# A change to a kernel

A Trainium2 kernel in raw Bass. Each change is traced through the code before it is run; then its result is given, and at the end why.

## The inputs

From the reference program:

~~~python
kernel_name = 'mk_vit_tower_d2_tok_img768_r4_accd10'
~~~

The reference program's inputs, by name, type and shape:

~~~text
x: float32 [4, 3, 224, 224]
L0_tok_conv_w: float32 [192, 3, 4, 4]
L0_tok_conv_b: float32 [192]
L0_tok_k_w: float32 [96, 192]
L0_tok_k_b: float32 [96]
L0_tok_v_w: float32 [96, 192]
L0_tok_v_b: float32 [96]
L0_tok_q_w: float32 [96, 192]
L0_tok_q_b: float32 [96]
L0_tok_proj_w: float32 [192, 96]
L0_tok_proj_b: float32 [192]
L0_attn_Wq: float32 [192, 64]
L0_attn_Wk: float32 [192, 64]
L0_attn_Wv: float32 [192, 192]
L0_attn_Wf: float32 [192, 64]
L0_attn_bf: float32 [64]
L0_attn_Wo: float32 [192, 192]
L0_attn_gamma: float32 [192]
L0_attn_beta: float32 [192]
L0_ffn_w1: float32 [192, 96]
L0_ffn_b1: float32 [96]
L0_ffn_w2: float32 [96, 8]
L0_ffn_b2: float32 [8]
L0_ffn_down_w: float32 [8, 192, 256]
L0_ffn_down_b: float32 [8, 256]
L0_ffn_up_w: float32 [8, 256, 192]
L0_ffn_gamma: float32 [192]
L0_ffn_beta: float32 [192]
L1_attn_w_qkv: float32 [576, 192]
L1_attn_w_proj: float32 [192, 192]
L1_attn_b_proj: float32 [192]
L1_ffn_w_in: float32 [1024, 192]
L1_ffn_g_in: float32 [192]
L1_ffn_w_out: float32 [192, 512]
L1_ffn_g_out: float32 [512]
~~~

## The kernel

This version passes the check below. Parts that the changes do not touch are left out, as marked.

~~~python
from contextlib import ExitStack
import concourse.bass as bass
from concourse import mybir
F32 = mybir.dt.float32
F32R = mybir.dt.float32r
BF16 = mybir.dt.bfloat16
U32 = mybir.dt.uint32
I32 = mybir.dt.int32
ACT = mybir.ActivationFunctionType
ALU = mybir.AluOpType
AX = mybir.AxisListType
B = 4
TOK = 3136
D = 192
KC = 96
T = 112
TPI = TOK // T
NT = B * TPI
CH = 448
TPC = CH // T
CPI = TOK // CH
NC = B * CPI
X1 = 49
LO = 64
XS = LO + X1
# ... lines 26 to 28 left out
HALF = 1664
# ... lines 30 to 38 left out
E = 8
# ... lines 40 to 43 left out
def allocator(nc, ctx, held=None):
    def sb(name, shape, dt=F32):
        return ctx.enter_context(nc.sbuf_tensor(name, shape, dt))
    def ps(name, shape, dt=F32):
        return ctx.enter_context(nc.psum_tensor(name, shape, dt))
# ... lines 49 to 54 left out
def mixer_phase(nc, ins, h, bns, eye, held):
    with ExitStack() as ctx:
        sb, ps, sem = allocator(nc, ctx, held)
# ... lines 58 to 69 left out
        xh = [sb(f"xh_{i}", [XS, HALF], F32R) for i in range(2)]
        xl = [sb(f"xl_{i}", [XS, HALF], F32R) for i in range(2)]
# ... lines 72 to 87 left out
        w_in = sem("w_in")
# ... lines 89 to 111 left out
        dvec = sem("dvec")
        proj_rden = sem("proj_rden")
        stat_out = sem("stat_out")
# ... lines 115 to 340 left out
        def _(dve):
# ... lines 342 to 385 left out
            def take_projected(g, r):
                dve.wait_ge(proj_mm, 2 * g + r + 1)
                two = pmisc[0:T, 0:2 * (D + 1)].rearrange("p (i c) -> p i c", i=2)
# ... lines 389 to 393 left out
            def take_stats(g):
                for q in range(TPC):
                    nc.vector.bn_stats(bns[:, g * TPC + q, :], h[:, g * TPC + q, :]).then_inc(stat_out, 1)
# ... lines 397 to 436 left out
def finish_stats(nc, name, bns, mean, rstd, vtok, eps, held=(), own=None):
    with ExitStack() as ctx:
        sb, ps, sem = allocator(nc, ctx, own)
# ... lines 440 to 442 left out
        done = sem(f"stats_{name}")
# ... lines 444 to 457 left out
        def _(dve):
# ... lines 459 to 471 left out
            def link(ins):
                count[0] = count[0] + 1
                ins.then_inc(done, 1)
                dve.wait_ge(done, count[0])
# ... lines 476 to 478 left out
def attend_route_phase(nc, ins, h, bns, mean, rstd, minus, eye, held, gate, slot, shift, tile_e, tile_r, down,
# ... lines 480 to 492 stand in the diff
        gam = sb("gam", [KC, 2])
        bet = sb("bet", [KC, 2])
        sgn = sb("sgn", [128, 1])
        mask = sb("mask", [T, T])
# ... lines 497 to 504 stand in the diff
        dec = sb("dec2", [128, CH])
# ... lines 506 to 513 left out
        hh = sb("hh2", [T, TPC, D])
# ... lines 515 to 518 left out
        nT = sb("nT2", [KC, 2, CH])
# ... lines 520 to 527 stand in the diff
        agg3 = sb("agg3r", [T, TPC, 2])
        veps3 = sb("veps3r", [T, TPC])
        xr = [sb(f"xr3_{i}", [T, TPC, 256]) for i in range(G3)]
        xrT = sb("xrT3", [KC, 2, CH])
        r1 = sb("r1", [KC + 1, CH])
# ... lines 533 to 536 left out
        both = sb("both3", [T, TPC, 1])
# ... lines 538 to 544 stand in the diff
        row = sb("row3", [T, TPC * 2])
        idx = [sb(f"idx3_{i}", [T, TPC * 2], U32) for i in range(G3)]
# ... lines 547 to 552 left out
        gone = sb("gone3", [1, 64, E])
# ... lines 554 to 560 stand in the diff
        pat = ps("pat2", [T, 512])
# ... lines 562 to 576 stand in the diff
        NR = 7
        def here(g):
# ... lines 579 to 589 stand in the diff
                sp.dma_start(down[:, :, 2 + half, :].bitcast(F32), ins["down"][:, half]).then_inc(down_in[half], 16)
            sp.wait_ge(R["w_ready"], 2)
            for n in range(E - 1):
# ... lines 593 to 599 stand in the diff
                    R["filled"], 16)
            sp.wait_ge(R["filled"], 16 * (2 * E - 1))
        @block.gpsimd
        def _(pool):
            for n, (buf, value) in enumerate(((ones[:], 1.0), (eps5[:], 1e-5), (mhalf[:], -0.5),
                                              (vt[:, :, D:V1], 1.0), (qt[M:128], 0.0), (kt[M:128], 0.0),
                                              (ktok[:, :, M:128], 0.0))):
                nc.gpsimd.memset(buf, value).then_inc(S["w_ready"], 1)
                pool.wait_ge(S["w_ready"], n + 1)
# ... lines 609 to 618 left out
            def factor_route(r):
                if r:
                    pool.wait_ge(R["rstd_out"], r)
                pool.wait_ge(R["agg_out"], r + 1)
                nc.gpsimd.tensor_tensor(veps3[:], agg3[:, :, 1], eps5[:], ALU.add).then_inc(R["veps_out"], 1)
                pool.wait_ge(R["veps_out"], r + 1)
                nc.gpsimd.tensor_tensor(rstd[:, r * TPC:(r + 1) * TPC], veps3[:], mhalf[:], ALU.pow).then_inc(
                    R["rstd_out"], 1)
            def scatter(r, tiles):
                if 0 in tiles:
                    pool.wait_ge(R["idx_out"], r + 1)
                for q in tiles:
                    for k in range(2):
# ... lines 632 to 644 stand in the diff
                    pool.wait_ge(R["high"], 2)
                    pool.wait_ge(S["rst_out"], 2)
                    nc.gpsimd.memset(down[64:128, :, 3, :].bitcast(F32), 0.0).then_inc(R["cleared"], 1)
                    pool.wait_ge(R["cleared"], 1)
            pool.wait_ge(R["split"], 2)
            for i in range(G3):
# ... lines 651 to 657 stand in the diff
            mm.then_inc(S["brow_mm"], 1)
            pe.wait_ge(S["w_ready"], 9)
            for c in range(2):
                mm = pe.matmul(pqk[0:KC, 0:D], ones[0:KC, 0:KC], wo[:, c, :], start=(c == 0), stop=(c == 1))
            mm.then_inc(S["brow_mm"], 1)
            pe.wait_ge(S["w_ready"], 10)
            def transpose_x(g):
                pe.wait_ge(S["xn_ready"], g + 1)
                if here(g - 3):
# ... lines 667 to 689 stand in the diff
                pe.wait_ge(S["qk_out"], g + 1)
# ... lines 691 to 697 left out
            def attend(g, tiles):
# ... lines 699 to 704 left out
                    pe.wait_ge(S["at_out"], g + 1)
# ... lines 706 to 712 stand in the diff
                                   skip_group_check=True)
                    if not (reset and q == 0):
                        mm = pe.matmul(num, qt[:, q * T:(q + 1) * T], snap[:, q, :], start=False, stop=True,
                                       skip_group_check=True)
                if TPC - 1 in tiles:
# ... lines 718 to 726 stand in the diff
                for q in range(TPC):
# ... lines 728 to 745 stand in the diff
                pe.wait_ge(R["rT_out"], r + 1)
                if r:
                    pe.wait_ge(R["lg_out"], r)
                for c in range(2):
                    mm = pe.matmul(prt, w1[:, c, :], xrT[:, c, :], start=(c == 0), stop=(c == 1))
                mm.then_inc(R["r1_mm"], 1)
            def logits(r):
                pe.wait_ge(R["r1_out"], r + 1)
                for q in range(TPC):
                    mm = pe.matmul(plg[:, q * E:(q + 1) * E], r1[:, q * T:(q + 1) * T], w2[:], start=True, stop=True,
                                   skip_group_check=True)
# ... lines 757 to 764 stand in the diff
                pe.matmul(out[:, 1:TPC, :], earlier[:], sel[:, 1:TPC, :], start=False, stop=False, skip_group_check=True)
                for q in range(1, TPC):
                    mm = pe.matmul(out[:, q + 1:TPC + 1, :], one,
                                   sel[:, q:q + 1, :].broadcast_to([T, TPC - q, E]), start=False, stop=(q == TPC - 1),
                                   skip_group_check=True)
                mm.then_inc(R["rank_mm"], 1)
            transpose_x(0)
# ... lines 772 to 785 stand in the diff
                if here(g):
# ... lines 787 to 792 stand in the diff
                    transpose_n(g)
# ... lines 794 to 800 left out
        def _(act):
            nc.scalar.preload_act_table_set("natural_log_exp_and_others")
            act.wait_ge(S["minus_out"], 1)
            def normalise(g):
                if g:
# ... lines 806 to 814 stand in the diff
                    act.wait_ge(scattered[r % G3], 16 * 2 * TPC * (r // G3))
                x = xr[r % G3]
                for q in range(TPC):
                    t = r * TPC + q
                    ac = nc.scalar.activation(x[:, q, 0:D], h[:, t, :], ACT.Identity, bias=minus[:, t:t + 1],
                                              scale=rstd[:, t:t + 1])
                ac.then_inc(R["half_out"], 1)
                act.wait_ge(R["half_out"], r + 1)
# ... lines 823 to 829 stand in the diff
                nc.scalar.activation(r1[0:KC], prt, ACT.Gelu, bias=b1[:]).then_inc(R["r1_out"], 1)
                nc.scalar.preload_act_table_set("natural_log_exp_and_others")
            def take_ex(r):
                act.wait_ge(R["lg_out"], r + 1)
# ... lines 834 to 840 stand in the diff
                act.wait_ge(S["gate_out"], 2 * g + 1)
                nc.scalar.activation(gates[:], gates[:], ACT.Ln, bias=1.0).then_inc(S["gate_out"], 1)
                act.wait_ge(S["elu_in"], g + 1)
                nc.scalar.activation(elu[:], elu[:], ACT.Exp).then_inc(S["elu_out"], 1)
# ... lines 845 to 851 stand in the diff
                nc.scalar.activation(dec[:], cum[:], ACT.Exp, scale=sgn[:]).then_inc(S["dec_out"], 1)
            def keys_out(g):
                act.wait_ge(S["ktr_mm"], g + 1)
# ... lines 855 to 869 stand in the diff
                values_out(0, i)
            decay(0)
            for g in range(NC + 3):
                if here(g - 2):
# ... lines 874 to 880 stand in the diff
                    gate(g + 1)
# ... lines 882 to 894 left out
                if g < 2:
                    high(g)
        @block.vector
# ... lines 898 to 904 stand in the diff
            ts.then_inc(S["w_ready"], 1)
            dve.wait_ge(S["brow_mm"], 1)
            nc.vector.tensor_copy(brow[:], pat[:, 0:D])
            for c in range(2):
                ts = nc.vector.tensor_scalar(wo[:, c, :], wo[:, c, :], gam[:, c:c + 1], None, ALU.mult)
            ts.then_inc(S["w_ready"], 1)
            dve.wait_ge(S["brow_mm"], 2)
            for c in range(2):
# ... lines 913 to 924 stand in the diff
                dve.wait_ge(S["hhc"], 3 * g + 1)
                nc.vector.reciprocal(den[:], den[:]).then_inc(S["hhc"], 1)
                dve.wait_ge(S["hhc"], 3 * g + 2)
                for q in range(TPC):
                    ts = nc.vector.tensor_scalar(hh[:, q, :], two[q // 2][:, q % 2, 0:D], den[:, q, :], None, ALU.mult)
                ts.then_inc(S["hh_out"], 1)
# ... lines 931 to 940 left out
            def gate_in(g):
                dve.wait_ge(S["ff_mm"], g + 1)
                nc.vector.tensor_scalar(gates[:], pff[:, 0:CH], bff[:], ZMIN, ALU.add, ALU.max).then_inc(S["gate_in"], 1)
            def elu_in(g):
                dve.wait_ge(S["qk_mm"], g + 1)
                nc.vector.tensor_scalar(elu[:], pqk[:, 0:CH], 0.0, None, ALU.min).then_inc(S["elu_in"], 1)
            def scan(g):
                dve.wait_ge(S["gate_out"], 2 * g + 2)
                nc.vector.tensor_tensor_scan(cum[:], ones[:], gates[:], 0.0 if g % CPI == 0 else tail[:],
                                             ALU.mult, ALU.subtract).then_inc(S["dvec"], 1)
                if g:
                    sums_aggr(g - 1)
                dve.wait_ge(S["dvec"], 3 * g + 1)
# ... lines 954 to 962 stand in the diff
                nc.vector.tensor_tensor(kt[0:M, :], elu[M:128, :], dec[M:128, :], ALU.mult).then_inc(S["qk_out"], 1)
            def mask_weights(g):
                dve.wait_ge(S["at_mm"], g + 1)
                nc.vector.tensor_tensor(at[:, :, :], pat[:, 0:CH].rearrange("p (q t) -> p q t", q=TPC),
                                        mask[:, :].unsqueeze(1).broadcast_to([T, TPC, T]), ALU.mult).then_inc(S["at_out"], 1)
            def add_out(g):
                dve.wait_ge(S["rst_out"], g + 1)
                for r in range(2):
# ... lines 971 to 977 stand in the diff
                dve.wait_ge(S["h_out"], g + 1)
                hs = h[:, g * TPC:(g + 1) * TPC, :]
                nc.vector.tensor_tensor(hs, hs, brow[:].unsqueeze(1).broadcast_to([T, TPC, D]),
                                        ALU.add).then_inc(S["bias_out"], 1)
            def take_stats(g):
                dve.wait_ge(S["bias_out"], g + 1)
                for q in range(TPC):
                    bs = nc.vector.bn_stats(bns[:, g * TPC + q, :], h[:, g * TPC + q, :])
                bs.then_inc(R["stat_out"], 1)
                dve.wait_ge(R["stat_out"], g + 1)
                for q in range(TPC):
                    ag = nc.vector.bn_aggr(agg3[:, q, :], bns[:, g * TPC + q, :])
                ag.then_inc(R["agg_out"], 1)
            def offset(r):
                dve.wait_ge(R["rstd_out"], r + 1)
                ts = slice(r * TPC, (r + 1) * TPC)
                nc.vector.scalar_tensor_tensor(minus[:, ts], agg3[:, :, 0], -1.0, rstd[:, ts], ALU.mult,
                                               ALU.mult).then_inc(R["off_out"], 1)
            links = [0]
            def link(ins):
                links[0] = links[0] + 1
                ins.then_inc(R["dvec"], 1)
                dve.wait_ge(R["dvec"], links[0])
# ... lines 1001 to 1007 left out
            def choose(r):
                dve.wait_ge(R["ex_out"], r + 1)
                nc.vector.tensor_reduce(total[:, :, 0], ex[:], AX.X, ALU.add)
                for q in range(TPC):
                    mx = nc.vector.max(top[:, q, :], ex[:, q, :])
                link(mx)
                nc.vector.tensor_tensor(both[:], top[:, :, 0:1], top[:, :, 1:2], ALU.add)
                for q in range(TPC):
                    mx = nc.vector.max_index(which[:, q, :], top[:, q, :], ex[:, q, :])
                link(mx)
                link(nc.vector.tensor_tensor(pick[:], number[:].unsqueeze(1).unsqueeze(1).broadcast_to([T, TPC, 2, E]),
                                             which[:, :, 0:2].unsqueeze(3).broadcast_to([T, TPC, 2, E]), ALU.is_equal))
                nc.vector.tensor_tensor(sel[:], pick[:, :, 0, :], pick[:, :, 1, :], ALU.add).then_inc(R["sel_out"], 1)
            def share(r):
                link(nc.vector.scalar_tensor_tensor(both[:], total[:], 1e-8, both[:], ALU.mult, ALU.add))
# ... lines 1023 to 1033 stand in the diff
                link(nc.vector.tensor_copy(slot[:, r * 2 * TPC:(r + 1) * 2 * TPC], row[:]))
            def split_low(half):
                rows = slice(0, 64 if half == 1 else 128)
                dve.wait_ge(R["high"], half + 1)
                lo = down[rows, :, 2 + half, :]
                nc.vector.tensor_tensor(lo, lo.bitcast(F32), down[rows, :, half, :].bitcast(F32),
                                        ALU.subtract).then_inc(R["split"], 1)
            def map_tiles():
                nc.vector.tensor_copy(fill[:], run[0:1]).then_inc(R["map_out"], 1)
                nc.vector.tensor_tensor(count[:], run[:], region[:], ALU.subtract)
                K = TOK * B // CH
                link(nc.vector.tensor_scalar(bound[:], steps[:, 0:K], float(CH), None, ALU.mult))
                link(nc.vector.tensor_tensor(more[:], count[:].unsqueeze(2).broadcast_to([T, E, K]),
                                             bound[:].unsqueeze(1).broadcast_to([T, E, K]), ALU.is_gt))
                link(nc.vector.tensor_reduce(need[:], more[:], AX.X, ALU.add))
                link(nc.vector.tensor_tensor_scan(cumul[:], ones[0:T, 0:E], need[:], 0.0, ALU.mult, ALU.add))
                link(nc.vector.tensor_tensor(past[:], cumul[0:1].unsqueeze(1).broadcast_to([1, 64, E]),
                                             steps[0:1].unsqueeze(2).broadcast_to([1, 64, E]), ALU.is_le))
                link(nc.vector.tensor_tensor(gone[:], past[:], need[0:1].unsqueeze(1).broadcast_to([1, 64, E]), ALU.mult))
                link(nc.vector.tensor_reduce(which_e[:], past[:], AX.X, ALU.add))
                link(nc.vector.tensor_reduce(gone_t[:], gone[:], AX.X, ALU.add))
                nc.vector.tensor_scalar(tile_e[:], which_e[:], float(E - 1), None, ALU.min).then_inc(R["map_out"], 1)
                link(nc.vector.tensor_tensor(gone_t[:], steps[0:1], gone_t[:], ALU.subtract))
                link(nc.vector.tensor_scalar(which_e[:], which_e[:], float(REGION), None, ALU.mult))
                nc.vector.scalar_tensor_tensor(tile_r[:], gone_t[:], float(CH), which_e[:], ALU.mult,
# ... lines 1059 to 1106 stand in the diff
        rows_in = nc.dram_tensor("rows_in", [ROWS, 256], F32, kind="Internal").ap()
        rows_out = nc.dram_tensor("rows_out", [NTILE * CH, D], F32, kind="Internal").ap()
        gate = sb("gate3", [T, NT, 2])
# ... lines 1110 to 1123 left out
def tile_phase(nc, ins, eye, down, slot, place, shift, tile_e, tile_r, rows_in, rows_out, held):
    with ExitStack() as ctx:
        sb, ps, sem = allocator(nc, ctx)
# ... lines 1127 to 1139 left out
        ptr = ps("ptr3b", [128, 2, 512])
        pz = [ps(f"pz{m}", [128, 512]) for m in range(2)]
        py = [ps(f"py3_{i}", [T, 2, 512]) for i in range(2)]
        names = ("w_in", "xtr_mm", "xT_out", "xL_out", "down_mm", "z_out", "zl_out", "up_mm", "y_out", "dvec", "high", "split")
        S = {n: sem(f"{n}_3b") for n in names}
# ... lines 1145 to 1149 left out
        def tiles(eng, tile):
# ... lines 1151 to 1195 left out
        def _(pe):
# ... lines 1197 to 1206 left out
            def down_product(t, i, n):
                pe.wait_ge(wd_in[i], 16 * (n + 1))
                pe.wait_ge(S["xL_out"], t + 1)
                for m in range(2):
                    if not isinstance(t, int) or t > 0:
                        pe.wait_ge(S["z_out"], 2 * t - 1 + m)
                    cols = slice(m * 128, (m + 1) * 128)
                    steps_ = ((0, xth[i][:, 0, :]), (0, xtl[i][:]), (2, xth[i][:, 0, :]),
# ... lines 1215 to 1247 left out
            def take_x(t, i):
                act.wait_ge(S["xtr_mm"], t + 1)
                if not isinstance(t, int) or t >= 2:
                    act.wait_ge(S["down_mm"], 2 * t - 2)
                nc.scalar.copy(xth[i][:, :, :], ptr[:, :, 0:CH]).then_inc(S["xT_out"], 1)
# ... lines 1253 to 1309 left out
                def link(ins):
                    step[0] = step[0] + 1
                    ins.then_inc(S["dvec"], 1)
                    dve.wait_ge(S["dvec"], step[0])
# ... lines 1314 to 1345 left out
        sb, ps, sem = allocator(nc, ctx)
        gam = sb("gam3", [T, D])
# ... lines 1348 to 1364 left out
        wh = sb("wh4", [128, 2, 2 * D], F32R)
        wl = sb("wl4", [128, 2, 2 * D], F32R)
# ... lines 1367 to 1369 left out
        xn = [sb(f"xn4_{i}", [T, TPC, 256]) for i in range(2)]
        xTA = sb("xTA4", [128, RING, CH])
        xTB = sb("xTB4", [RB + 1, RING, CH])
        xh = sb("xh4", [128, 2, CH], F32R)
        xl = sb("xl4", [128, CH], F32R)
# ... lines 1375 to 1385 left out
        ptr = ps("ptr4", [128, 2, 512])
        pqk = [ps(f"pqk4_{i}", [128, 512]) for i in range(2)]
# ... lines 1388 to 1394 left out
        S = {n: sem(f"{n}_4") for n in names}
# ... lines 1396 to 1399 left out
        def here(g):
            return 0 <= g < NC
# ... lines 1402 to 1425 left out
                nc.gpsimd.tensor_tensor(veps[:], agg[:, :, 1], eps5[:], ALU.add).then_inc(S["veps_out"], 1)
# ... lines 1427 to 1469 left out
            def q_and_k(g, b, c):
                for m in range(3):
                    if m == 0:
                        pe.wait_ge(S["xL_out"], g + 1)
                    if m == 0 and g:
                        pe.wait_ge(S["a_sum"], 2 * g)
                    elif m == 1 and g:
                        pe.wait_ge(S["b_sum"], g)
                        if b and c <= 2:
                            pe.wait_ge(S[("t2_out", "m1_out", "wi_out")[c]], b)
                    elif m == 2:
                        pe.wait_ge(S["a_sum"], 2 * g + 1)
                    cols = slice(m * 128, (m + 1) * 128)
                    steps = ((wh[:, 0, cols], xh[:, 0, :]), (wh[:, 0, cols], xl[:]), (wl[:, 0, cols], xh[:, 0, :]),
                             (wh[:, 1, cols], xh[:, 1, :]), (wl[:, 1, cols], xh[:, 1, :]))
                    for n, (w, x) in enumerate(steps):
                        mm = pe.matmul(pqk[m % 2][:, 0:CH], w, x, start=(n == 0), stop=(n == 4))
                    mm.then_inc(S["qk_mm"], 1)
# ... lines 1488 to 1650 left out
            def offset(g):
                dve.wait_ge(S["rst_out"], g + 1)
                nc.vector.scalar_tensor_tensor(off[:], agg[:, :, 0], -1.0, rst[:], ALU.mult,
                                               ALU.mult).then_inc(S["off_out"], 1)
# ... lines 1655 to 1697 left out
            def link(ins):
                links[0] = links[0] + 1
                ins.then_inc(S["dvec"], 1)
                dve.wait_ge(S["dvec"], links[0])
# ... lines 1702 to 1735 left out
                    nc.vector.tensor_copy(wh[:, :, dst], wT[:, :, src]).then_inc(S["split"], 1)
# ... lines 1737 to 1790 left out
        sb, ps, sem = allocator(nc, ctx)
# ... lines 1792 to 1797 left out
        ones = sb("ones5", [128, 128])
# ... lines 1799 to 1807 left out
        xr = sb("xr5", [T, TPC, D])
        xq = sb("xq5", [T, TPC, D], BF16)
        xT = sb("xT5", [KC, 2, CH], BF16)
# ... lines 1811 to 1835 left out
        S = {n: sem(f"{n}_5") for n in names}
# ... lines 1837 to 1939 left out
            def take_x(g):
                act.wait_ge(S["xtr_mm"], g + 1)
                nc.scalar.copy(xT[:, :, :], pxt[:, :, :]).then_inc(S["xT_out"], 1)
# ... lines 1943 to 1996 left out
            def link(ins):
                step[0] = step[0] + 1
                ins.then_inc(S["dvec"], 1)
                dve.wait_ge(S["dvec"], step[0])
# ... lines 2001 to 2007 left out
            nc.vector.tensor_tensor(fac[:], fac[:], rstd[:], ALU.mult).then_inc(S["w_ready"], 1)
# ... lines 2009 to 2022 left out
            nc.vector.tensor_scalar(winq[:], win[:], -1.0, None, ALU.max).then_inc(S["w_ready"], 1)
            link(nc.vector.tensor_scalar(wout[:], wout[:], wsc[:, 3:4], MAGIC, ALU.mult, ALU.add))
            link(nc.vector.tensor_scalar(wout[:], wout[:], MAGIC, 1.0, ALU.subtract, ALU.min))
            nc.vector.tensor_scalar(woutq[:], wout[:], -1.0, None, ALU.max).then_inc(S["w_ready"], 1)
# ... lines 2027 to 2116 left out
def vit_tower(nc, ins, out):
    with ExitStack() as ctx:
        sb, ps, sem = allocator(nc, ctx)
        h = sb("h", [T, NT, D])
        bns = sb("bns", [T, NT, 6])
        eye = sb("eye", [128, 128])
# ... lines 2123 to 2125 left out
        minus = sb("minus", [T, NT])
# ... lines 2127 to 2133 left out
def kernel(**inputs):
# ... lines 2135 to 2138 left out
    lay = {}
# ... lines 2140 to 2161 left out
    e48 = np.zeros((1, 128), np.float32)
    e48[0, 48] = e48[0, LO + 48] = 1.0
    lay["e48"] = e48
# ... lines 2165 to 2174 stand in the diff
    lay["sgn"] = np.repeat(np.float32([1.0, -1.0]), 64)[:, None]
    lay["mask"] = np.triu(np.ones((T, T), np.float32))
    E = 8
    def parts(w):
# ... lines 2179 to 2184 stand in the diff
    lay["up"] = f["L0_ffn_up_w"].reshape(E, 2, 128, D).transpose(2, 0, 1, 3)
    lay["gam3"] = np.broadcast_to(f["L0_ffn_gamma"], (T, D))
    lay["bet3"] = np.broadcast_to(f["L0_ffn_beta"], (T, D))
    lay["before"] = np.triu(np.ones((T, T), np.float32), 1)
    lay["number"] = np.broadcast_to(np.arange(E, dtype=np.float32), (T, E))
# ... lines 2190 to 2201 left out
    arrays, ins = {}, {}
# ... lines 2203 to 2205 left out
        ins[name] = nc.dram_tensor(f"in_{name}", a.shape, mybir.dt.from_np(a.dtype), kind="ExternalInput").ap()
# ... lines 2207 to 2210 left out
~~~

## The check

Each version is built for the chip and then run in the instruction-level simulator with its race detector on. The run must end, and the outputs must be finite and agree with the reference within bounds. A version can fail by a data race, a semaphore race, a deadlock, NaN or inf, wrong values, a read of memory that it has not written, or a refusal by the build. The simulator fills memory that was never written with NaN and refuses most reads of bytes that still belong to an earlier tile.

## Change 1, to the kernel above

~~~diff
--- before.py
+++ after.py
@@ -480,13 +480,14 @@
                        rows_in, scattered):
     M = 64
     V1 = D + 1
+    VS = D + 2
     G3 = 3
     with ExitStack() as ctx:
         sb, ps, sem = allocator(nc, ctx, held)
-        wqk = sb("wqk", [KC, 2, 128])
-        wff = sb("wff", [KC, 2, 128])
+        wxh = sb("wxh2", [128, 2, 256 + D], F32R)
+        wxl = sb("wxl2", [128, 2, 256 + D], F32R)
+        wx = sb("wx2", [128, 2, 256 + D])
         bff = sb("bff", [128, 1])
-        wv = sb("wv", [KC, 2, D])
         wo = sb("wo", [KC, 2, D])
         betb = sb("betb", [KC, 2, T])
         brow = sb("brow2", [T, D])
@@ -497,8 +498,9 @@
         ones = sb("ones_scan", [128, CH])
         eps5 = sb("eps5", [T, TPC])
         mhalf = sb("mhalf4", [T, TPC])
-        xn = sb("xn2", [T, TPC, D])
-        xT = sb("xT2", [KC, 2, CH])
+        xn = sb("xn2", [T, TPC, 256])
+        xh = sb("xh2", [128, 2, CH], F32R)
+        xl = sb("xl2", [128, CH], F32R)
         gates = sb("gate2", [128, CH])
         elu = sb("elu2", [128, CH])
         cum = sb("cum2", [128, CH])
@@ -520,8 +522,10 @@
         w1 = sb("w1_3", [KC, 2, KC])
         b1 = sb("b1_3", [KC, 1])
         w2 = sb("w2_3", [KC + 1, E])
-        earlier = sb("before3", [T, T])
+        earlier = sb("before3", [T, T], F32R)
+        all_rows = sb("ones3", [T, T], F32R)
         number = sb("number3", [T, E])
+        before = sb("before_in3", [T, T])
         region = sb("region3", [T, E])
         steps = sb("steps3", [T, 64])
         zero = sb("zero3", [T, TPC * 256])
@@ -538,7 +542,7 @@
         top = sb("top3", [T, TPC, E])
         which = sb("which3", [T, TPC, E], U32)
         pick = sb("pick3", [T, TPC, 2, E])
-        sel = sb("sel3", [T, TPC, E])
+        sel = sb("sel3", [T, TPC, E], F32R)
         run = sb("run3", [T, E])
         pos = sb("pos3", [T, TPC, E])
         spot = sb("spot3", [T, TPC, 2, E])
@@ -554,7 +558,7 @@
         which_e = sb("which_e3", [1, 64])
         gone_t = sb("gone_t3", [1, 64])
         fill = sb("fill3", [1, E], I32)
-        ptr = ps("ptr2", [KC, 2, 512])
+        ptr = ps("ptr2", [128, 2, 512])
         pqk = ps("pqk2", [128, 512])
         pff = ps("pff2", [128, 512])
         pvo = ps("pvo2", [T, 2, 512])
@@ -562,15 +566,15 @@
         pst = ps("pst2", [128, 512])
         prt = pat[0:KC, 0:CH]
         plg = pat[:, CH:CH + TPC * E]
-        prk = pqk[0:T, 0:(TPC + 1) * E]
-        names = ("w_in", "w_ready", "brow_mm", "minus_out", "xn_ready", "xtr_mm", "xT_out", "qk_mm", "ff_mm", "v_mm",
+        prk = ptr[0:T, 0, CH:CH + (TPC + 1) * E]
+        names = ("w_in", "w_ready", "brow_mm", "minus_out", "xn_ready", "xtr_mm", "xn_half", "xH_out", "xL_out", "wx_in", "wx_high", "wx_low", "qk_mm", "ff_mm", "v_mm",
                  "v_out", "bias_out", "ntr_mm", "nT_out", "wo_mm", "h_out", "gate_in", "gate_out", "elu_in", "elu_out",
                  "cum_out", "dec_out", "qk_out", "ktr_mm", "ktok_out", "at_mm", "at_out", "st_mm", "snap_out",
                  "num_mm", "hhc", "hh_out", "agg_out", "rst_out", "dvec", "poolc")
         S = {n: sem(f"{n}_2") for n in names}
-        route_names = ("w_in", "w_ready", "down_in", "high", "split", "cleared", "stat_out", "agg_out", "veps_out", "rstd_out", "off_out",
+        route_names = ("w_in", "w_ready", "down_in", "high", "split", "cleared", "ranks_ready", "stat_out", "agg_out", "veps_out", "rstd_out", "off_out",
                        "half_out", "xr_ready", "rtr_mm", "rT_out", "r1_mm", "r1_out", "lg_mm", "mx_out", "lg_out",
-                       "ex_out", "sel_out", "rank_mm", "rank_out", "idx_out", "dvec", "map_out", "filled")
+                       "ex_out", "sel_out", "rank_mm", "pos_out", "rank_out", "idx_out", "dvec", "map_out", "filled")
         R = {n: sem(f"{n}_3") for n in route_names}
         down_in = [sem(f"down_in{i}_3") for i in range(2)]
         block = ctx.enter_context(nc.Block())
@@ -579,11 +583,12 @@
             return 0 <= g < NC
         @block.sync
         def _(sp):
-            for dst, name in ((wqk, "wqk"), (wff, "wff"), (bff, "bff"), (wv, "wv"), (gam, "gam2"),
+            sp.dma_start(wx[:], ins["wx"]).then_inc(S["wx_in"], 16)
+            for dst, name in ((bff, "bff"), (gam, "gam2"),
                               (bet, "bet2"), (sgn, "sgn"), (mask, "mask")):
                 sp.dma_start(dst[:], ins[name]).then_inc(S["w_in"], 16)
             sp.dma_start(wo[:], ins["wo2"]).then_inc(S["w_in"], 16)
-            for dst, name in ((w1[:], "w1"), (b1[:], "b1"), (w2[:], "w2"), (earlier[:], "before"),
+            for dst, name in ((w1[:], "w1"), (b1[:], "b1"), (w2[:], "w2"), (before[:], "before"),
                               (number[:], "number"), (region[:], "region"), (steps[:], "steps")):
                 sp.dma_start(dst, ins[name]).then_inc(R["w_in"], 16)
             for half in range(2):
@@ -593,7 +598,7 @@
                 r0 = E * REGION + n * CH
                 sp.dma_start(rows_in[r0:r0 + CH].rearrange("(p q) d -> p (q d)", p=T), zero[:]).then_inc(
                     R["filled"], 16)
-            sp.wait_ge(R["map_out"], 3)
+            sp.wait_ge(R["map_out"], 1)
             for e in range(E):
                 r0 = sp.value_load(fill[0:1, e:e + 1], min_val=0, max_val=ROWS - CH)
                 sp.dma_start(rows_in[bass.ds(r0, CH)].rearrange("(p q) d -> p (q d)", p=T), zero[:]).then_inc(
@@ -632,13 +637,13 @@
                         nc.gpsimd.indirect_dma_start(
                             rows_in, bass.IndirectOffsetOnAxis(ap=idx[r % G3][:, 2 * q + k:2 * q + k + 1], axis=0),
                             xr[r % G3][:, q, :], None).then_inc(scattered[r % G3], 16)
-            for g in range(NC + 3):
-                if here(g - 3):
-                    scatter(g - 3, (0, 1))
+            for g in range(NC + 4):
+                if here(g - 4):
+                    scatter(g - 4, (0, 1))
                 if here(g - 1):
                     factor_route(g - 1)
-                if here(g - 3):
-                    scatter(g - 3, (2, 3))
+                if here(g - 4):
+                    scatter(g - 4, (2, 3))
                 if here(g):
                     factor(g)
                 if g == 1:
@@ -651,7 +656,7 @@
                 pool.wait_ge(scattered[i], 16 * 2 * TPC * len(range(i, NC, G3)))
         @block.tensor
         def _(pe):
-            pe.wait_ge(S["w_in"], 16 * 9)
+            pe.wait_ge(S["w_in"], 16 * 6)
             pe.wait_ge(S["w_ready"], 8)
             for c in range(2):
                 mm = pe.matmul(pat[:, 0:D], betb[:, c, :], wo[:, c, :], start=(c == 0), stop=(c == 1))
@@ -667,23 +672,29 @@
                     pe.wait_ge(R["rT_out"], g - 2)
                 for q in range(TPC):
                     for c in range(2):
-                        mm = pe.transpose(ptr[:, c, q * T:(q + 1) * T], xn[:, q, c * KC:(c + 1) * KC], eye[0:T, 0:T])
+                        mm = pe.transpose(ptr[:, c, q * T:(q + 1) * T], xn[:, q, c * 128:(c + 1) * 128], eye[0:T, 0:T])
                 mm.then_inc(S["xtr_mm"], 1)
             def project(g):
-                pe.wait_ge(S["xT_out"], g + 1)
-                if here(g - 4):
-                    pe.wait_ge(R["rank_out"], g - 3)
-                for dst, w, done in ((pff, wff, "ff_mm"), (pqk, wqk, "qk_mm")):
-                    for c in range(2):
-                        mm = pe.matmul(dst[:, 0:CH], w[:, c, :], xT[:, c, :], start=(c == 0), stop=(c == 1))
+                pe.wait_ge(S["xL_out"], g + 1)
+                if g == 0:
+                    pe.wait_ge(S["wx_low"], 1)
+                for dst, cols, done in ((pff, slice(128, 256), "ff_mm"), (pqk, slice(0, 128), "qk_mm")):
+                    steps_ = ((wxh[:, 0, cols], xh[:, 0, :]), (wxh[:, 0, cols], xl[:]), (wxl[:, 0, cols], xh[:, 0, :]),
+                              (wxh[:, 1, cols], xh[:, 1, :]), (wxl[:, 1, cols], xh[:, 1, :]))
+                    for n, (w, x) in enumerate(steps_):
+                        mm = pe.matmul(dst[:, 0:CH], w, x, start=(n == 0), stop=(n == 4))
                     mm.then_inc(S[done], 1)
             def values(g):
                 if g:
                     pe.wait_ge(S["hh_out"], g)
-                for q in range(TPC):
-                    for c in range(2):
-                        mm = pe.matmul(pvo[:, q // 2, (q % 2) * V1:(q % 2) * V1 + D], xT[:, c, q * T:(q + 1) * T],
-                                       wv[:, c, :], start=(c == 0), stop=(c == 1), skip_group_check=True)
+                wh, wl = wxh[:, :, 256:256 + D], wxl[:, :, 256:256 + D]
+                for q in range(TPC):
+                    ts = slice(q * T, (q + 1) * T)
+                    steps_ = ((xh[:, 0, ts], wh[:, 0]), (xh[:, 0, ts], wl[:, 0]), (xl[:, ts], wh[:, 0]),
+                              (xh[:, 1, ts], wh[:, 1]), (xh[:, 1, ts], wl[:, 1]))
+                    for n, (x, w) in enumerate(steps_):
+                        mm = pe.matmul(pvo[:, q // 2, (q % 2) * VS:(q % 2) * VS + D], x, w,
+                                       start=(n == 0), stop=(n == 4), skip_group_check=True)
                     if q % 2 == 1:
                         mm.then_inc(S["v_mm"], 1)
             def weights(g):
@@ -706,7 +717,7 @@
                 for q in tiles:
                     if g or q:
                         pe.wait_ge(S["snap_out"], g * TPC + q)
-                    num = pvo[:, q // 2, (q % 2) * V1:(q % 2 + 1) * V1]
+                    num = pvo[:, q // 2, (q % 2) * VS:(q % 2) * VS + V1]
                     pe.matmul(pst[:, 0:V1], ktok[:, q, :], vt[:, q, :], start=(reset and q == 0), stop=True,
                               skip_group_check=True).then_inc(S["st_mm"], 1)
                     mm = pe.matmul(num, at[:, q, :], vt[:, q, :], start=True, stop=(reset and q == 0),
@@ -718,9 +729,11 @@
                     mm.then_inc(S["num_mm"], 1)
             def transpose_n(g):
                 pe.wait_ge(S["hh_out"], g + 1)
+                if here(g - 3):
+                    pe.wait_ge(R["rank_out"], g - 2)
                 for q in range(TPC):
                     for c in range(2):
-                        mm = pe.transpose(ptr[:, c, q * T:(q + 1) * T], hh[:, q, c * KC:(c + 1) * KC], eye[0:T, 0:T])
+                        mm = pe.transpose(ptr[0:KC, c, q * T:(q + 1) * T], hh[:, q, c * KC:(c + 1) * KC], eye[0:T, 0:T])
                 mm.then_inc(S["ntr_mm"], 1)
             def wo_out(g):
                 pe.wait_ge(S["nT_out"], g + 1)
@@ -728,18 +741,20 @@
                     if q % 2 == 0 and g + 1 < NC:
                         pe.wait_ge(S["v_out"], 2 * g + 3 + q // 2)
                     for c in range(2):
-                        mm = pe.matmul(pvo[:, q // 2, (q % 2) * V1:(q % 2) * V1 + D], nT[:, c, q * T:(q + 1) * T],
+                        mm = pe.matmul(pvo[:, q // 2, (q % 2) * VS:(q % 2) * VS + D], nT[:, c, q * T:(q + 1) * T],
                                        wo[:, c, :], start=(c == 0), stop=(c == 1), skip_group_check=True)
                     if q % 2 == 1:
                         mm.then_inc(S["wo_mm"], 1)
             def transpose_r(r):
                 pe.wait_ge(R["xr_ready"], r + 1)
                 pe.wait_ge(S["nT_out"], min(r + 2, NC))
+                if r >= 2:
+                    pe.wait_ge(R["rank_out"], r - 1)
                 if r:
                     pe.wait_ge(R["rT_out"], r)
                 for q in range(TPC):
                     for c in range(2):
-                        mm = pe.transpose(ptr[:, c, q * T:(q + 1) * T], xr[r % G3][:, q, c * KC:(c + 1) * KC],
+                        mm = pe.transpose(ptr[0:KC, c, q * T:(q + 1) * T], xr[r % G3][:, q, c * KC:(c + 1) * KC],
                                           eye[0:T, 0:T])
                 mm.then_inc(R["rtr_mm"], 1)
             def router(r):
@@ -757,8 +772,12 @@
                 mm.then_inc(R["lg_mm"], 1)
             def rank(r):
                 pe.wait_ge(R["sel_out"], r + 1)
+                if here(r + 4):
+                    pe.wait_ge(S["xL_out"], r + 5)
+                if here(r + 1):
+                    pe.wait_ge(R["rT_out"], r + 2)
                 out = prk.rearrange("p (q e) -> p q e", e=E)
-                one = ones[0:T, 0:T]
+                one = all_rows[:]
                 pe.matmul(out[:, 0:1, :], earlier[:], sel[:, 0:1, :], start=True, stop=True, skip_group_check=True)
                 pe.matmul(out[:, 1:TPC + 1, :], one, sel[:, 0:1, :].broadcast_to([T, TPC, E]), start=True, stop=False,
                           skip_group_check=True)
@@ -772,14 +791,12 @@
             project(0)
             values(0)
             pe.wait_ge(R["w_in"], 16 * NR)
+            pe.wait_ge(R["ranks_ready"], 1)
             for g in range(NC + 3):
                 if here(g - 2):
                     transpose_r(g - 2)
                 if here(g):
                     weights(g)
-                if here(g - 3):
-                    rank(g - 3)
-                if here(g):
                     attend(g, (0, 1))
                 if here(g + 1):
                     transpose_x(g + 1)
@@ -787,6 +804,8 @@
                     attend(g, (2, 3))
                 if here(g - 2):
                     router(g - 2)
+                if here(g - 3):
+                    rank(g - 3)
                 if here(g + 1):
                     project(g + 1)
                 if here(g):
@@ -806,9 +825,11 @@
                     act.wait_ge(S["xtr_mm"], g)
                 for q in range(TPC):
                     t = g * TPC + q
-                    ac = nc.scalar.activation(xn[:, q, :], h[:, t, :], ACT.Identity, bias=minus[:, t:t + 1],
+                    ac = nc.scalar.activation(xn[:, q, 0:D], h[:, t, :], ACT.Identity, bias=minus[:, t:t + 1],
                                               scale=rstd[:, t:t + 1])
-                ac.then_inc(S["xn_ready"], 1)
+                ac.then_inc(S["xn_half"], 1)
+                act.wait_ge(S["xn_half"], g + 1)
+                nc.scalar.copy(xn[:, :, D:256], xn[:, :, 128:D]).then_inc(S["xn_ready"], 1)
             def normalise_route(r):
                 act.wait_ge(R["off_out"], r + 1)
                 if r >= G3:
@@ -823,7 +844,7 @@
                 nc.scalar.copy(x[:, :, D:256], x[:, :, 128:D]).then_inc(R["xr_ready"], 1)
             def take_r(r):
                 act.wait_ge(R["rtr_mm"], r + 1)
-                nc.scalar.copy(xrT[:, :, :], ptr[:, :, 0:CH]).then_inc(R["rT_out"], 1)
+                nc.scalar.copy(xrT[:, :, :], ptr[0:KC, :, 0:CH]).then_inc(R["rT_out"], 1)
             def take_hidden(r):
                 nc.scalar.preload_act_table(ACT.Gelu)
                 act.wait_ge(R["r1_mm"], r + 1)
@@ -834,7 +855,7 @@
                 nc.scalar.activation(ex[:], lg[:], ACT.Exp).then_inc(R["ex_out"], 1)
             def take_n(g):
                 act.wait_ge(S["ntr_mm"], g + 1)
-                nc.scalar.copy(nT[:, :, :], ptr[:, :, 0:CH]).then_inc(S["nT_out"], 1)
+                nc.scalar.copy(nT[:, :, :], ptr[0:KC, :, 0:CH]).then_inc(S["nT_out"], 1)
             def gate(g):
                 act.wait_ge(S["gate_in"], g + 1)
                 nc.scalar.activation(gates[:], gates[:], ACT.Exp, scale=-1.0).then_inc(S["gate_out"], 1)
@@ -845,7 +866,7 @@
             def values_out(g, i):
                 act.wait_ge(S["v_mm"], 2 * g + i + 1)
                 nc.scalar.copy(vt[:, 2 * i:2 * i + 2, 0:D],
-                               pvo[:, i, 0:2 * V1].rearrange("p (q v) -> p q v", q=2)[:, :, 0:D]).then_inc(
+                               pvo[:, i, 0:2 * VS].rearrange("p (q v) -> p q v", q=2)[:, :, 0:D]).then_inc(
                                    S["v_out"], 1)
             def decay(g):
                 act.wait_ge(S["cum_out"], g + 1)
@@ -855,15 +876,21 @@
                 nc.scalar.copy(ktok[:, :, 0:M],
                                pff[0:T, 0:TPC * 128].rearrange("p (q m) -> p q m", q=TPC)[:, :, 0:M]).then_inc(
                     S["ktok_out"], 1)
-            def states(g):
-                for q in range(TPC):
+            def high_x(g):
+                act.wait_ge(S["xtr_mm"], g + 1)
+                nc.scalar.copy(xh[:, :, :], ptr[:, :, 0:CH]).then_inc(S["xH_out"], 1)
+            def states(g, tiles):
+                for q in tiles:
                     act.wait_ge(S["st_mm"], g * TPC + q + 1)
                     nc.scalar.copy(snap[:, (q + 1) % TPC, :], pst[:, 0:V1]).then_inc(S["snap_out"], 1)
             def high(half):
                 act.wait_ge(down_in[half], 16)
                 nc.scalar.copy(down[:, :, half, :], down[:, :, 2 + half, :].bitcast(F32)).then_inc(R["high"], 1)
             normalise(0)
+            act.wait_ge(S["wx_in"], 16)
+            nc.scalar.copy(wxh[:], wx[:]).then_inc(S["wx_high"], 1)
             act.wait_ge(S["w_ready"], 10)
+            high_x(0)
             normalise(1)
             gate(0)
             for i in range(2):
@@ -874,7 +901,11 @@
                     take_r(g - 2)
                 if here(g):
                     keys_out(g)
-                    states(g)
+                    states(g, (0, 1, 2))
+                if here(g + 1):
+                    high_x(g + 1)
+                if here(g):
+                    states(g, (3,))
                 if here(g - 2):
                     take_hidden(g - 2)
                 if here(g + 1):
@@ -898,7 +929,7 @@
         def _(dve):
             nc.vector.scalar_tensor_tensor(minus[:], mean[:], -1.0, rstd[:], ALU.mult, ALU.mult).then_inc(
                 S["minus_out"], 1)
-            dve.wait_ge(S["w_in"], 16 * 9)
+            dve.wait_ge(S["w_in"], 16 * 6)
             dve.wait_ge(S["w_ready"], 7)
             for c in range(2):
                 ts = nc.vector.tensor_scalar(betb[:, c, :], ones[0:KC, 0:T], bet[:, c:c + 1], None, ALU.mult)
@@ -913,12 +944,14 @@
                 ts = nc.vector.scalar_tensor_tensor(wo[:, c, :], pqk[0:KC, 0:D], -1.0 / D, wo[:, c, :],
                                                     ALU.mult, ALU.add)
             ts.then_inc(S["w_ready"], 1)
-            def take_x(g):
-                dve.wait_ge(S["xtr_mm"], g + 1)
-                nc.vector.tensor_copy(xT[:, :, :], ptr[:, :, 0:CH]).then_inc(S["xT_out"], 1)
+            def low_x(g):
+                dve.wait_ge(S["xH_out"], g + 1)
+                nc.vector.tensor_tensor(xl[:], ptr[:, 0, 0:CH], xh[:, 0, :].bitcast(F32), ALU.subtract)
+                nc.vector.tensor_tensor(xh[64:128, 1, :], ptr[64:128, 1, 0:CH], xh[64:128, 1, :].bitcast(F32),
+                                        ALU.subtract).then_inc(S["xL_out"], 1)
             def sums_out(g):
                 dve.wait_ge(S["num_mm"], g + 1)
-                two = [pvo[:, i, 0:2 * V1].rearrange("p (q v) -> p q v", q=2) for i in range(2)]
+                two = [pvo[:, i, 0:2 * VS].rearrange("p (q v) -> p q v", q=2) for i in range(2)]
                 for i in range(2):
                     ts = nc.vector.tensor_scalar(den[:, 2 * i:2 * i + 2, :], two[i][:, :, D:V1], 1e-6, None, ALU.add)
                 ts.then_inc(S["hhc"], 1)
@@ -954,9 +987,10 @@
                 nc.vector.tensor_copy(tail[:], cum[:, CH - 1:CH]).then_inc(S["dvec"], 1)
                 dve.wait_ge(S["dvec"], 3 * g + 2)
                 nc.vector.tensor_scalar(cum[:], cum[:], -20.0, 20.0, ALU.max, ALU.min).then_inc(S["cum_out"], 1)
-            def q_and_k(g):
+            def elu_out(g):
                 dve.wait_ge(S["elu_out"], g + 1)
                 nc.vector.scalar_tensor_tensor(elu[:], pqk[:, 0:CH], 0.0, elu[:], ALU.max, ALU.add).then_inc(S["dvec"], 1)
+            def q_and_k(g):
                 dve.wait_ge(S["dvec"], 3 * g + 3)
                 dve.wait_ge(S["dec_out"], g + 1)
                 nc.vector.scalar_tensor_tensor(qt[0:M, :], elu[0:M, :], M ** -0.5, dec[0:M, :], ALU.mult, ALU.mult)
@@ -971,7 +1005,7 @@
                     dve.wait_ge(S["wo_mm"], 2 * g + r + 1)
                     for i in range(2):
                         hs = h[:, g * TPC + 2 * r + i, :]
-                        tt = nc.vector.scalar_tensor_tensor(hs, pvo[:, r, i * V1:i * V1 + D],
+                        tt = nc.vector.scalar_tensor_tensor(hs, pvo[:, r, i * VS:i * VS + D],
                                                             rst[:, 2 * r + i:2 * r + i + 1], hs, ALU.mult, ALU.add)
                 tt.then_inc(S["h_out"], 1)
             def add_bias(g):
@@ -1023,11 +1057,13 @@
                 link(nc.vector.reciprocal(both[:], both[:]))
                 nc.vector.tensor_tensor(gate[:, r * TPC:(r + 1) * TPC, :], top[:, :, 0:2],
                                         both[:].broadcast_to([T, TPC, 2]), ALU.mult)
+            def take_rank(r):
+                dve.wait_ge(R["rank_mm"], r + 1)
+                nc.vector.tensor_tensor(pos[:], prk[:, 0:TPC * E].rearrange("p (q e) -> p q e", e=E),
+                                        run[:].unsqueeze(1).broadcast_to([T, TPC, E]), ALU.add).then_inc(R["pos_out"], 1)
+                dve.wait_ge(R["pos_out"], r + 1)
+                nc.vector.tensor_tensor(run[:], prk[:, TPC * E:(TPC + 1) * E], run[:], ALU.add).then_inc(R["rank_out"], 1)
             def places(r):
-                dve.wait_ge(R["rank_mm"], r + 1)
-                link(nc.vector.tensor_tensor(pos[:], prk[:, 0:TPC * E].rearrange("p (q e) -> p q e", e=E),
-                                             run[:].unsqueeze(1).broadcast_to([T, TPC, E]), ALU.add))
-                nc.vector.tensor_tensor(run[:], prk[:, TPC * E:(TPC + 1) * E], run[:], ALU.add).then_inc(R["rank_out"], 1)
                 link(nc.vector.tensor_tensor(spot[:], pick[:], pos[:].unsqueeze(2).broadcast_to([T, TPC, 2, E]), ALU.mult))
                 link(nc.vector.tensor_reduce(row[:], spot[:].rearrange("p q k e -> p (q k) e"), AX.X, ALU.add))
                 nc.vector.tensor_copy(idx[r % G3][:], row[:]).then_inc(R["idx_out"], 1)
@@ -1059,48 +1095,63 @@
                                                ALU.add).then_inc(R["map_out"], 1)
                 nc.vector.tensor_scalar(shift[:, 1:E], need[:, 0:E - 1], float(CH), float(REGION), ALU.mult,
                                         ALU.subtract)
-            take_x(0)
+            dve.wait_ge(S["wx_high"], 1)
+            nc.vector.tensor_tensor(wxl[:, 0], wx[:, 0], wxh[:, 0].bitcast(F32), ALU.subtract)
+            nc.vector.tensor_tensor(wxl[64:128, 1], wxh[64:128, 1].bitcast(F32), wxh[64:128, 1].bitcast(F32), ALU.subtract)
+            nc.vector.tensor_tensor(wxl[0:64, 1], wx[0:64, 1], wxh[0:64, 1].bitcast(F32),
+                                    ALU.subtract).then_inc(S["wx_low"], 1)
+            low_x(0)
             gate_in(0)
             elu_in(0)
             scan(0)
+            elu_out(0)
             q_and_k(0)
             dve.wait_ge(R["w_in"], 16 * NR)
             nc.vector.tensor_copy(run[:], region[:])
+            nc.vector.tensor_copy(earlier[:], before[:])
+            nc.vector.tensor_copy(all_rows[:], ones[0:T, 0:T]).then_inc(R["ranks_ready"], 1)
             for g in range(NC + 3):
                 if here(g):
                     mask_weights(g)
                 if here(g - 1):
                     add_bias(g - 1)
+                    take_stats(g - 1)
                 if here(g - 3):
-                    places(g - 3)
-                    share(g - 3)
-                if here(g - 1):
-                    take_stats(g - 1)
+                    choose(g - 3)
                 if here(g + 1):
-                    take_x(g + 1)
+                    low_x(g + 1)
                 if here(g):
                     sums_out(g)
+                if here(g - 3):
+                    take_rank(g - 3)
+                if not here(g + 1) and here(g - 3):
+                    places(g - 3)
+                if g == NC + 2:
+                    map_tiles()
+                if here(g + 1):
+                    gate_in(g + 1)
+                if here(g):
                     sums_stats(g)
                 if here(g + 1):
-                    gate_in(g + 1)
                     elu_in(g + 1)
-                if here(g - 1):
-                    offset(g - 1)
-                if here(g + 1):
                     scan(g + 1)
+                    elu_out(g + 1)
                 elif here(g):
                     sums_aggr(g)
                 if here(g - 2):
                     softmax_head(g - 2)
+                if here(g - 1):
+                    offset(g - 1)
                 if here(g + 1):
                     q_and_k(g + 1)
+                if here(g + 1) and here(g - 3):
+                    places(g - 3)
+                if here(g - 3):
+                    share(g - 3)
                 if here(g):
                     add_out(g)
-                if here(g - 2):
-                    choose(g - 2)
                 if g < 2:
                     split_low(g)
-            map_tiles()
 def expert_phases(nc, ins, h, bns, mean, rstd, minus, eye, held, scattered):
     with ExitStack() as ctx:
         sb, ps, sem = allocator(nc, ctx)
@@ -2165,10 +2216,7 @@
     lay["eye"] = np.eye(128, dtype=np.float32)
     def pieces(w, n=2):
         return w.reshape(n, w.shape[0] // n, -1).transpose(1, 0, 2)
-    lay["wqk"] = pieces(np.concatenate([f["L0_attn_Wq"], f["L0_attn_Wk"]], 1))
-    lay["wff"] = pieces(np.concatenate([f["L0_attn_Wf"], f["L0_attn_Wf"]], 1))
     lay["bff"] = np.concatenate([f["L0_attn_bf"], f["L0_attn_bf"]])[:, None]
-    lay["wv"] = pieces(f["L0_attn_Wv"])
     lay["wo2"] = pieces(f["L0_attn_Wo"])
     lay["gam2"] = f["L0_attn_gamma"].reshape(2, KC).T
     lay["bet2"] = f["L0_attn_beta"].reshape(2, KC).T
@@ -2179,6 +2227,8 @@
         return np.stack([w[0:128], np.concatenate([w[128:D], w[128:D]], 0)], 1)
     lay["w1"] = pieces(f["L0_ffn_w1"])
     lay["b1"] = f["L0_ffn_b1"][:, None]
+    lay["wx"] = parts(np.concatenate([f["L0_attn_Wq"], f["L0_attn_Wk"], f["L0_attn_Wf"], f["L0_attn_Wf"],
+                                      f["L0_attn_Wv"]], 1))
     lay["w2"] = np.concatenate([f["L0_ffn_w2"], f["L0_ffn_b2"][None]], 0)
     lay["down"] = parts(f["L0_ffn_down_w"].transpose(1, 0, 2).reshape(D, E * 256)).reshape(128, 2, E, 256)
     lay["downb"] = f["L0_ffn_down_b"].reshape(E * 2, 128).T
~~~

### Trace

1. The hunks, in order.
- Allocation: `VS = 194`; `wqk`, `wff`, `wv` give way to `wxh`, `wxl` (F32R) and `wx`, each [128, 2, 448].
- `xn` widens to 256; `xT` gives way to `xh`, `xl` (F32R).
- `earlier`, `sel` become F32R; `all_rows`, `before` are new.
- `ptr` takes 128 partitions; `prk` moves from `pqk` to `ptr[0:T, 0, 448:488]`; new semaphores.
- SP: `wx` load on `wx_in`; fewer `w_in` loads; the `map_out` wait falls from 3 to 1.
- Pool: scatter lags by 4, loop of NC + 4.
- PE: `w_in` 96; 128-column transposes; five-matmul groups in `project` and `values`; `pvo` stride VS; new waits in `transpose_n`, `transpose_r`, `rank`; `rank` moves after `router`.
- ACT: `xn_half`, `high_x`, `wxh` copy, split `states`.
- DVE: `low_x`, `wxl`, `elu_out`, `take_rank`, reordered loop, `map_tiles` moved inside.
- Host: `lay["wx"]`.

2. Counts. `w_in` now has bff, gam, bet, sgn, mask, wo: six loads, 96, matching `16 * 6` on PE and DVE. `R["w_in"]` keeps 7 loads. `S["dvec"]` still gains three per chunk: two in `scan`, one in `elu_out`, which precedes `q_and_k` and its wait for `3 * g + 3`. SP reads only `fill`, whose copy is the first `map_out` increment, so 1 suffices for the SP reads.

3. Values of the split. After `high_x` and `low_x`, `xh[:, 1]` holds the high part of features 128..191 in rows 0..63 and the low part in rows 64..127, since `normalise` copies `xn[:, :, 128:D]` into `D:256`. `parts` duplicates `w[128:D]`, and `wxl[64:128, 1]` is `wxh - wxh = 0`. The five steps give hi·hi, lo·hi and hi·lo for both halves. In `pvo`, 2·194 = 388 columns fit a bank of 512, and the output offset 194 is even. `high_x` overwriting `xh` waits on `xtr_mm` g+1, issued on PE after `project(g-1)`; the place of `values` in the loop is left out.

4. Banks. `ptr` is [128, 2, 512] fp32, so `ptr[:, 0]` is one bank and `prk` shares it with every `c = 0` transpose output (columns 0..447). The Trainium skill, "PSUM — Partial Sum Buffer", states that two engines on one bank and quadrant collide even at disjoint columns, reads against reads included. Every user of bank 0 must therefore be ordered against `rank(r)` on PE and the two reads in `take_rank(r)` on DVE. Both sit in iteration g = r + 3.

5. `rank(r)` against earlier readers. It waits `xL_out >= r + 5`, which is `low_x(g+1)`, itself behind `xH_out`, so `high_x(g+1)` is covered. It waits `rT_out >= r + 2`, which is `take_r(g-2)`. For `take_n(g-1)`: `transpose_r(g-2)` earlier in the iteration waits `nT_out >= min(g, NC)`. At r = 24 (g = 27) `here(28)` fails and `xL_out` is skipped; `low_x(27)` was awaited by `rank(23)` with value 28. These readers are all ordered before the write.

6. PE writers after `take_rank(r)`. `transpose_n(g)` waits `rank_out >= g - 2`, the last read of `take_rank(g-3)`. `transpose_r(r)` waits `rank_out >= r - 1`; in iteration g+1, r = g-1, value g-2 again. For g+1 = 29, `transpose_r(27)` waits 26, `take_rank(25)` of iteration 28. `transpose_x(g+2)` follows `transpose_r(g-1)` on PE. `rank(r+1)` waits `sel_out >= r + 2`, from `choose(r+1)`, later on DVE than `take_rank(r)`. ACT readers `take_n(g)` and `take_r` wait on those transposes, so they follow `take_rank`. No read overlaps a read here.

7. `transpose_x(g+1)` against `low_x(g)` and `take_n(g-1)`: `project(g)` waited `xL_out >= g+1` earlier on PE; `transpose_r(g-2)` covers `nT_out` from g = 2. Lines between 665 and 672 show only the `rT_out` wait; at g = 1 the `nT_out` cover comes from `wo_out(0)`, whose place is left out. `transpose_n(g)` follows `project(g+1)` and its `xL_out` wait.

8. Accumulation in `rank`. The second matmul has `start=True` and clears the bank's bits; columns 456..487 are then set and added to. Column group 0 was finished before. Transposed data stays, since only bits are cleared. Output offset 448 and inner run 8 are even.

9. The removed wait in `project`, `rank_out >= g - 3`. Did it also guard `pqk` and `pff` against DVE reads? `project(g+1)` waits `xL_out >= g + 2`, from `low_x(g+1)`, issued on DVE after `elu_in(g)`, `elu_out(g)` and `gate_in(g)`; `q_and_k(g)` waited for `elu_out` to complete. The `keys_out(g)` read of `pff` precedes `high_x(g+1)` on ACT.

10. Deadlock. Iteration g on PE: `rank(g-3)` needs `choose(g-3)` and `low_x(g+1)`. `choose` needs `take_ex(g-3)` from the prior iteration, before `high_x(g+1)` or in left-out lines. `low_x(g+1)` needs `high_x(g+1)`, after `states(g, (0,1,2))`, which needs `st_mm` of q = 2, issued after a wait for `snap_out` of q = 1. PE issues `transpose_x(g+1)` before `attend(g, (2, 3))`. DVE `sums_out(g)` needs `num_mm`, before `rank`; `take_rank` needs `rank_mm`, before `project(g+1)`, which `gate_in(g+1)` needs. Pool at iteration g needs `places(g-4)` from DVE iteration g-1, and `take_stats(g-1)`. No cycle shows in the printed lines; part of the ACT order is left out.

11. Same-engine DVE hazards. The Trainium skill, "VectorE: DVE Perf Modes", warns that the drain does not protect a read after a write on one engine. `places(r)` reads `pos` after the `pos_out` wait. `share(r)` reads `both`, `total` from `choose(r)` behind links. `take_stats` waits `bias_out`. `agg3` is rewritten in `take_stats(g)` after `offset(g-1)` waited `rstd_out`. The first `low_x` write to `xl` carries no increment, but the next DVE op does.

12. `map_tiles` at g = 30. Previously `places(27)` wrote `run` (increment `rank_out`), then several `link` waits followed before `map_tiles` read it. Now `take_rank(27)` writes `run`, `not here(31) and here(27)` calls `places(27)`, whose `link` waits on later DVE ops come before `tensor_copy(fill[:], run[0:1])`. The queue is FIFO and the linked ops come after the write, so the read is covered as before. At middle trips the `pos` op reads `run` many waits after its write. `take_rank(0)` reads `run` from `region`, behind `ranks_ready` via `rank_mm`.

13. New names. `earlier`, `all_rows` are written by DVE after `R["w_in"]`; PE waits `ranks_ready`. `wx` is read by DVE behind `wx_high`. F32R operands are all written by engine ops with F32R outputs. The `low_x` second op has one PSUM and one SBUF input, both at partition 64. SBUF grows by about 10.5 KiB for the `wx` trio less 3.5 KiB removed, plus about 3.6 KiB; the total cannot be formed.

14. Forecast. No certain fault was found. The riskiest access is `prk` sharing bank 0 of `ptr`, closed by `pe.wait_ge(R["rank_out"], g - 2)`, `r - 1`, and the `xL_out` and `rT_out` waits in `rank`. Remaining risks are space, F32R operand rules and the left-out ACT order. A pass is expected.

Verdict before the run: it passes the check (chance of passing: 62 in 100).

### Result

The version failed with a data race.

~~~text
RaceCondition: Single-core race (core 0)
WRITE(top3) without proper synchronization with prior op READ(top3) which is DVE instruction #2878, but this WRITE is only synchronized with DVE instructions through #2877.
Prior Instruction I-13148 : DVE TensorTensor wait:S[dvec_3]>=208 out=[dt.float32@gate3_set+200:[[224, 112], [1, 8]]] in=[dt.float32@top3_set:[[32, 112], [8, 4], [1, 2]], dt.float32@both3_set:[[4, 112], [1, 4], [0, 2]]] op=AluOpType.mult 
Current Instruction I-13151 : DVE Max out=[dt.float32@top3_set:[[32, 112], [1, 8]]] in=[dt.float32@ex_set:[[32, 112], [1, 8]]] 
~~~

## Trying a fix

The prior read is the last op of `share`: `gate3_set+200` is 8r with r = 25, so it runs at g = 28. It is DVE #2878, issued after the wait for `dvec_3` at 208, and carries no increment. The racing write is `nc.vector.max` into `top` in `choose(26)`, at g = 29. Until g = 28, `add_bias(g - 1)` and `take_stats(g - 1)` wait on later DVE work first; at g = 29 and 30 both are skipped, and `add_out` is gone too. `ex_out` traces to `softmax_head(26)`, ahead of `share(25)`. Moving `choose(g - 3)` into the next iteration set this off. The gate multiply must be complete before `top` is overwritten. Linking it inside `share` supplies that for both `choose(26)` and `choose(27)`; `total` and `both` are already covered by links.

~~~diff
--- before.py
+++ after.py
@@ -1056,6 +1056,6 @@
                 link(nc.vector.scalar_tensor_tensor(both[:], total[:], 1e-8, both[:], ALU.mult, ALU.add))
                 link(nc.vector.reciprocal(both[:], both[:]))
-                nc.vector.tensor_tensor(gate[:, r * TPC:(r + 1) * TPC, :], top[:, :, 0:2],
-                                        both[:].broadcast_to([T, TPC, 2]), ALU.mult)
+                link(nc.vector.tensor_tensor(gate[:, r * TPC:(r + 1) * TPC, :], top[:, :, 0:2],
+                                             both[:].broadcast_to([T, TPC, 2]), ALU.mult))
             def take_rank(r):
                 dve.wait_ge(R["rank_mm"], r + 1)
~~~

The gate multiply now increments `R["dvec"]` and DVE waits for it, so no later `max` can overwrite `top` early. `link` counts its own increments, so later waits shift along with it, and no space or new cross-engine wait is added. The run had already reached the tail, so most steady-state ordering held. What remains is a fault in the last two iterations, in `map_tiles`, in a later phase or in the values; a pass is likely. Chance of passing: 85 in 100.

The patched version passed the check.

The run confirms that the gate op's missing order was the whole failure in this check; the patched version was not run on a chip. The patch cures the fault: DVE waits for the op before `choose` rewrites `top`. It adds the wait on every trip, though only the pairs at g = 28/29 and 29/30 lacked cover. The text before the run blames the move of `choose(g - 3)` into the next iteration; the move of `share(g - 3)` behind `softmax_head(g - 2)` is what took the cover away. No part of the change is undone, and the printed code shows no second place to mend.

## Why change 1 failed

The deciding rule comes from the message: a DVE write after a DVE read of the same bytes needs a wait or an explicit drain that covers the read.

Before the change, each trip ran `share(g - 3)`, then `softmax_head(g - 2)`, then `choose(g - 2)`. `take_ex` on ACT waits for `lg_out`, likely raised by `softmax_head` in left-out lines, so `ex_out` then also covered the gate op ahead of it, at g = 29 too. The Trainium skill, "VectorE: DVE Perf Modes", measures a read after a write on one engine, so harm from this write after a read on a chip is unsettled.

The trace in hindsight. Step 11 stopped short. It says "`share(r)` reads `both`, `total` from `choose(r)` behind links" and tests `share` only for reads after writes. It omits the third source, `top`, and never asks what orders the next `choose` after the unlinked gate op. Step 1 noted the "reordered loop", yet no step listed the DVE order from `share` to the next `choose` on the tail trips.

One move decided it: `softmax_head` now precedes `share` within a trip, so `ex_out` no longer covers the gate op. Had `choose(g - 2)` stayed at the end of the same trip, it would still follow `share(g - 3)` without that cover at g = 28 and 29. At g = 28, `add_bias(27)` and `take_stats(27)` still stand between `share(24)` and `choose(25)`. Two pairs lack that cover: `share(25)` with `choose(26)`, and `share(26)` with `choose(27)`.

Step 14 ranked the `ptr` bank first, which the patched version leaves unchanged.

To carry over. When a change reorders the stages of a software-pipelined loop on one engine in raw Bass, write out the instruction order for the middle trips and for the tail trips, where guarded stages drop out. For each op off TensorE, with or without an increment, check that a wait or an explicit drain covers it before the next write to its inputs and before the next use of its outputs.
